# A change to a kernel

A Trainium2 kernel in Tile for eight cores. Each change is traced through the code before it is run; then its result is given, and at the end why.

## The reference

~~~python
import numpy as np
import jax
import jax.numpy as jnp
def _softmax(x, axis=-1):
    return jax.nn.softmax(x, axis=axis)
def _gelu(x):
    return jax.nn.gelu(x, approximate=True)
def _silu(x):
    return jax.nn.silu(x)
def _sigmoid(x):
    return jax.nn.sigmoid(x)
def _layernorm(x, axis=-1, eps=1e-05):
    m = jnp.mean(x, axis=axis, keepdims=True)
    v = jnp.var(x, axis=axis, keepdims=True)
    return (x - m) / jnp.sqrt(v + eps)
def _scatter_add(tgt, idx, src, axis=0):
    return tgt.at[idx].add(src)
def _segment_sum(src, seg, n):
    return jax.ops.segment_sum(src, seg, n)
kernel_name = 'mk_flamingo_gated_d1_seqx_r8_f744bf'
def setup_float32(seed: int=0):
    np.random.seed(seed)
    _w = jnp.asarray
    def _rec_inputs():
        import jax
        import jax.numpy as jnp
        _rk = jax.random.key(0)
        x = 7.22e-05 + 1 * jax.random.normal(jax.random.fold_in(_rk, 1), (32, 128, 128), jnp.float32)
        _lenS = 128 - jax.random.randint(jax.random.fold_in(_rk, 7), (32,), 0, max(1, 128 // 4) + 1, jnp.int32)
        _lenS2 = 128 - jax.random.randint(jax.random.fold_in(_rk, 8), (32,), 0, max(1, 128 // 4) + 1, jnp.int32)
        _ctx_1024P = jax.random.normal(jax.random.fold_in(_rk, 11), (32, 16, 128), jnp.float32)
        _ctx_1024c = jax.random.dirichlet(jax.random.fold_in(_rk, 511), 0.3 * jnp.ones((16,), jnp.float32), (32, 128))
        _ctx_1024t = jnp.einsum('bsk,bkd->bsd', _ctx_1024c, _ctx_1024P)
        _ctx_1024t = _ctx_1024t * jax.lax.rsqrt(jnp.mean(jnp.square(_ctx_1024t)) + 1e-12) * 0.953939
        ctx_1024 = 4.13588e-05 + 0.999923 * (_ctx_1024t + 0.3 * jax.random.normal(jax.random.fold_in(_rk, 611), (32, 128, 128), jnp.float32))
        _g = jax.random.normal(jax.random.fold_in(_rk, 9001), (2, 1), jnp.float32)
        _g = jnp.sign(_g) * jnp.maximum(jnp.abs(_g), 1.0) + (_g == 0) * 1.0
        g_xattn = _g[0]
        g_ffn = _g[1]
        return (x, ctx_1024, g_xattn, g_ffn)
    x, ctx_1024, g_xattn, g_ffn = _rec_inputs()
    def _L0_xattn_setup():
        import jax, jax.numpy as jnp
        import numpy as np
        D_MODEL = 128
        H = 16
        D_K = D_MODEL // H
        key = jax.random.key(0)
        ks = jax.random.split(key, 8)
        B, S = (4, 256)
        q = jax.random.normal(ks[0], (B, S, D_MODEL), dtype=jnp.float32)
        k = jax.random.normal(ks[1], (B, S, D_MODEL), dtype=jnp.float32)
        v = jax.random.normal(ks[2], (B, S, D_MODEL), dtype=jnp.float32)
        scale = 1.0 / np.sqrt(D_MODEL)
        W_q = jax.random.normal(ks[3], (H, D_MODEL, D_K), dtype=jnp.float32) * scale
        W_k = jax.random.normal(ks[4], (H, D_MODEL, D_K), dtype=jnp.float32) * scale
        W_v = jax.random.normal(ks[5], (H, D_MODEL, D_K), dtype=jnp.float32) * scale
        W_o = jax.random.normal(ks[6], (D_MODEL, H * D_K), dtype=jnp.float32) * scale
        b_o = jax.random.normal(ks[7], (D_MODEL,), dtype=jnp.float32) * 0.01
        return {'q': q, 'k': k, 'v': v, 'W_q': W_q, 'W_k': W_k, 'W_v': W_v, 'W_o': W_o, 'b_o': b_o}
    _L0_xattn_all = _L0_xattn_setup()
    _L0_xattn_in = {k: v for k, v in _L0_xattn_all.items() if k in ('W_q', 'W_k', 'W_v', 'W_o', 'b_o')}
    del _L0_xattn_all
    def _L0_ffn_setup():
        import jax, jax.numpy as jnp
        import numpy as np
        EMB = 128
        FF = 4 * EMB
        def _ternary(w):
            scale = jnp.maximum(jnp.mean(jnp.abs(w)), 1e-08)
            w_t = jnp.clip(jnp.round(w / scale), -1.0, 1.0)
            return w + jax.lax.stop_gradient(w_t - w)
        key = jax.random.key(0)
        kx, k1, k2, kb1, kb2 = jax.random.split(key, 5)
        x = jax.random.normal(kx, (4, 256, EMB), dtype=jnp.float32)
        lim1 = 1.0 / np.sqrt(EMB)
        lim2 = 1.0 / np.sqrt(FF)
        W1 = jax.random.uniform(k1, (FF, EMB), jnp.float32, -lim1, lim1)
        b1 = jax.random.uniform(kb1, (FF,), jnp.float32, -lim1, lim1)
        W2 = jax.random.uniform(k2, (EMB, FF), jnp.float32, -lim2, lim2)
        b2 = jax.random.uniform(kb2, (EMB,), jnp.float32, -lim2, lim2)
        return {'x': x, 'W1': W1, 'b1': b1, 'W2': W2, 'b2': b2}
    _L0_ffn_all = _L0_ffn_setup()
    _L0_ffn_in = {k: v for k, v in _L0_ffn_all.items() if k in ('W1', 'b1', 'W2', 'b2')}
    del _L0_ffn_all
    return {'x': x, 'ctx_1024': ctx_1024, 'g_xattn': g_xattn, 'g_ffn': g_ffn, 'L0_xattn_W_q': _L0_xattn_in['W_q'], 'L0_xattn_W_k': _L0_xattn_in['W_k'], 'L0_xattn_W_v': _L0_xattn_in['W_v'], 'L0_xattn_W_o': _L0_xattn_in['W_o'], 'L0_xattn_b_o': _L0_xattn_in['b_o'], 'L0_ffn_W1': _L0_ffn_in['W1'], 'L0_ffn_b1': _L0_ffn_in['b1'], 'L0_ffn_W2': _L0_ffn_in['W2'], 'L0_ffn_b2': _L0_ffn_in['b2']}
def reference_float32(x, ctx_1024, g_xattn, g_ffn, L0_xattn_W_q, L0_xattn_W_k, L0_xattn_W_v, L0_xattn_W_o, L0_xattn_b_o, L0_ffn_W1, L0_ffn_b1, L0_ffn_W2, L0_ffn_b2):
    import jax
    import jax.numpy as jnp
    def _L0_xattn_ref(q, k, v, W_q, W_k, W_v, W_o, b_o):
        import jax, jax.numpy as jnp
        import numpy as np
        D_MODEL = 128
        H = 16
        D_K = D_MODEL // H
        qh = jnp.einsum('bsd,hdk->hbsk', q, W_q)
        kh = jnp.einsum('bsd,hdk->hbsk', k, W_k)
        vh = jnp.einsum('bsd,hdk->hbsk', v, W_v)
        scores = jnp.einsum('hbsk,hbtk->hbst', qh, kh) / jnp.sqrt(jnp.asarray(D_K, qh.dtype))
        attn = jax.nn.softmax(scores, axis=-1)
        out = jnp.einsum('hbst,hbtk->hbsk', attn, vh)
        out = jnp.transpose(out, (1, 2, 0, 3)).reshape(q.shape[0], q.shape[1], H * D_K)
        return out @ W_o.T + b_o
    def _L0_ffn_ref(x, W1, b1, W2, b2):
        import jax, jax.numpy as jnp
        import numpy as np
        EMB = 128
        FF = 4 * EMB
        def _ternary(w):
            scale = jnp.maximum(jnp.mean(jnp.abs(w)), 1e-08)
            w_t = jnp.clip(jnp.round(w / scale), -1.0, 1.0)
            return w + jax.lax.stop_gradient(w_t - w)
        h = jnp.einsum('bsd,fd->bsf', x, _ternary(W1)) + b1
        h = jax.nn.gelu(h, approximate=False)
        out = jnp.einsum('bsf,df->bsd', h, _ternary(W2)) + b2
        return out
    x = x + jnp.tanh(g_xattn[0]) * _L0_xattn_ref(_layernorm(x, axis=-1), ctx_1024, ctx_1024, L0_xattn_W_q, L0_xattn_W_k, L0_xattn_W_v, L0_xattn_W_o, L0_xattn_b_o)
    x = x + jnp.tanh(g_ffn[0]) * _L0_ffn_ref(_layernorm(x, axis=-1), L0_ffn_W1, L0_ffn_b1, L0_ffn_W2, L0_ffn_b2)
    return x
_drawn_inputs = setup_float32
def setup_float32(seed=0):
    import zlib
    import numpy as np
    out = dict(_drawn_inputs(seed))
    spreads = {}
    factors = {'L0_xattn_b_o': 7.742, 'L0_ffn_b1': 8.0, 'L0_ffn_b2': 200.0}
    for name, (base, spread) in spreads.items():
        noise = np.random.default_rng([zlib.crc32(name.encode()), seed]).standard_normal(out[name].shape)
        drawn = base * np.exp(spread * noise) if base else spread * noise
        out[name] = jnp.asarray(drawn.astype(out[name].dtype))
    for name, factor in factors.items():
        out[name] = (out[name] * factor).astype(out[name].dtype)
    return out
def setup_inputs():
    return {k: jnp.asarray(v).astype(jnp.bfloat16) for k, v in setup_float32(0).items()}
def reference(**inputs):
    out = reference_float32(**{k: v.astype(jnp.float32) for k, v in inputs.items()})
    return jax.tree.map(lambda v: v.astype(jnp.bfloat16), out)
~~~

## The kernel

This version passes the check below.

~~~python
import contextlib
import concourse.bass as bass
import concourse.tile as tile
from concourse import mybir
from concourse.libnrt import get_dma_mask_from_physical, logical_to_physical_core_id
BF16 = mybir.dt.bfloat16
F32 = mybir.dt.float32
ACT = mybir.ActivationFunctionType
ALU = mybir.AluOpType
AX = mybir.AxisListType
NB = 4
S = 128
D = 128
H = 16
DK = 8
EPS = 1e-5
SCALE = 1.0 / 8.0**0.5
ORDER = """
    mf nident bn0 m4 sel4 aggr0 eps0 ctr rstd0 wtr ccopy qapply0 bn1 1 qtr0 wcopy bn2 aggr1 aggr2
    wsum0 eps1 3 kmm0 bn3 kmm1 rstd1 qcopy0 aggr3 vmm kcopy0 eps2 qmm0 qmm0b tanh qapply1 rstd2
    qmaska qmask0 qmaskb vcopy wsum1 qapply3 14 scores0 kcopy1 qtr1 wthrmm1 exp0 qapply2 qcopy1
    wthr1 qmm1 scores1 bog qmask1 w2negb obase0 qtr2 exp1 pv0 qcopy2 scores2 w2posb qmm2 wotr exp2
    scores3 woprep qmask2 w2nega pv1 exp3 recip0 scores4 w2posa norm0 qmask3 pv2 exp4 pv3 scores5
    recip1 norm1 otr0 wthrmm0 exp5 ocopy0 scores6 wthr0 w1pos omm0 otr1 pv4 w1neg keep0 pv5 exp6
    ocopy1 scores7 lbn0 recip2 laggr0 norm2 obase1 leps0 omm1 exp7 otr2 pv6 lrstd0 ocopy2 obase2
    recip3a omm2 norm3a lbn2 table pv7 lbn1 wback0 laggr2 recip3b leps2 norm3 lrstd2 laggr1 obase3
    leps1 lapply0 otr3 wback1 wout0 lrstd1 lapply2 ltr0 ocopy3 fb0 lapply1 wout1 ltr2 omm3 lcopy0
    fb1 lbn3 keep1 f10 keep2 lcopy2 laggr3 ltr1 keep3 fb2 leps3 gelu0 lcopy1 fb3 lrstd3 f11 f20
    lapply3 gelu1 f12 fin0 ltr3 gelu2 lcopy3 f21 f13 fin1 f22 gelu3 fin2 f23 fin3
"""
def input_shard_spec():
    eight = ("core_a", "core_b", "hbm")
    return {"x": (eight, None, None), "ctx_1024": (eight, None, None)}
def kernel(tc: tile.TileContext, ins: dict, outs: list) -> None:
    nc = tc.nc
    x, ctx = ins["x"], ins["ctx_1024"]
    out = outs[0]
    Pool = mybir.EngineType.Pool
    SP = mybir.EngineType.SP
    PE, DVE, ACTE = mybir.EngineType.PE, mybir.EngineType.DVE, mybir.EngineType.Activation
    with (
        tc.sbuf_pool(name="const", bufs=1) as const,
        tc.sbuf_pool(name="work", bufs=2) as work,
        tc.psum_pool(name="ps_m", bufs=2) as ps_m,
        tc.psum_pool(name="ps_1", bufs=1) as ps_1,
        contextlib.ExitStack() as stack,
        tc.manual_schedule(engines={PE, DVE, ACTE, Pool, SP}),
    ):
        pools = {"s": stack.enter_context(tc.psum_pool(name="ps_s", bufs=2))}
        ps_s = pools["s"]
        def late_bank(shape, name):
            if "t" not in pools:
                stack.close()
                pools["t"] = stack.enter_context(tc.psum_pool(name="ps_t", bufs=4))
            return pools["t"].tile(shape, F32, name=name, tag="t")
        def bank(shape, dt, name):
            return ps_m.tile(shape, dt, name=name, tag="m")
        xr = const.tile([S, NB, D], BF16, name="xr")
        cr = const.tile([128, 4, D], BF16, name="cr")
        wqkv = const.tile([128, D * DK], BF16, name="wqkv")
        w3 = [ins[f"L0_xattn_W_{n}"].rearrange("h d k -> h (d k)") for n in "qkv"]
        gt = const.tile([128, 2], BF16, name="gt")
        w1n = const.tile([128, 4, D], BF16, name="w1n")
        w2n = const.tile([128, 512], BF16, name="w2n")
        won = const.tile([128, 128], BF16, name="won")
        bo = const.tile([1, 128], BF16, name="bo")
        bias = const.tile([128, 3, 128], BF16, name="bias")
        ones = const.tile([128, 128], BF16, name="ones")
        nc.vector.memset(ones[:], 1.0)
        warm = const.tile([128, 1], F32, name="warm")
        nc.vector.memset(warm[:], 0.0)
        nc.scalar.activation(warm[:], warm[:], ACT.Exp)
        nhalf = const.tile([128, NB], F32, name="nhalf")
        nc.vector.memset(nhalf[:], -0.5)
        onesf = const.tile([128, 128], F32, name="onesf")
        nc.vector.memset(onesf[:], 1.0)
        nc.vector.memset(wqkv[32:64, :], 0.0)
        nc.vector.memset(wqkv[64:128, :], 0.0)
        nc.vector.memset(bias[:], 0.0)
        nc.gpsimd.dma_start(out=cr[:], in_=ctx.rearrange("b (q i) d -> (b q) i d", i=4))
        nc.sync.dma_start(out=xr[:, 0, :], in_=x[0])
        nc.sync.dma_start(out=wqkv[0:16, :], in_=w3[0])
        nc.sync.dma_start(out=wqkv[16:32, :], in_=w3[1])
        nc.sync.dma_start(out=wqkv[32:48, :], in_=w3[2])
        nc.sync.dma_start(out=xr[:, 1:NB, :], in_=x[1:NB].rearrange("b s d -> s b d"))
        nc.sync.dma_start(out=w1n[:], in_=ins["L0_ffn_W1"].rearrange("(c p) d -> p c d", p=128))
        nc.sync.dma_start(out=w2n[:], in_=ins["L0_ffn_W2"][:, :])
        nc.sync.dma_start(out=won[:], in_=ins["L0_xattn_W_o"][:, :])
        nc.sync.dma_start(out=gt[:, 0:1], in_=ins["g_xattn"][:].partition_broadcast(128))
        nc.sync.dma_start(out=gt[:, 1:2], in_=ins["g_ffn"][:].partition_broadcast(128))
        nc.sync.dma_start(out=bo[:], in_=ins["L0_xattn_b_o"][:].unsqueeze(0))
        nc.sync.dma_start(out=bias[0:4, 0, :], in_=ins["L0_ffn_b1"][:].rearrange("(c p) -> c p", c=4))
        nc.sync.dma_start(out=bias[0:1, 1, :], in_=ins["L0_ffn_b2"][:].unsqueeze(0))
        ident = const.tile([128, 128], BF16, name="ident")
        nc.gpsimd.affine_select(
            out=ident[:], in_=ones[:], compare_op=ALU.is_equal, fill=0.0,
            base=0, pattern=[[-1, 128]], channel_multiplier=1,
        )
        mk = const.tile([128, 4, 4], BF16, name="mk")
        nc.gpsimd.affine_select(
            out=mk[:], in_=ones[:, 0:16].rearrange("p (j g) -> p j g", j=4), compare_op=ALU.is_ge, fill=0.0,
            base=0, pattern=[[-8, 4], [-32, 4]], channel_multiplier=1,
        )
        nc.gpsimd.affine_select(
            out=mk[:], in_=mk[:], compare_op=ALU.is_ge, fill=0.0,
            base=7, pattern=[[8, 4], [32, 4]], channel_multiplier=-1,
        )
        mf = const.tile([128, 4], F32, name="mf")
        m4 = const.tile([128, 4, S], BF16, name="m4")
        sel4 = const.tile([128, 4, 128], BF16, name="sel4")
        vau = const.tile([128, NB, H, DK + 1], BF16, name="vau")
        spare = ps_s.tile([128, 2, 512], F32, name="spare", tag="s")
        def spin(n):
            for _ in range(n):
                nc.tensor.matmul(spare[:, 0, 0:128], ones[:], ones[:], start=True, stop=True)
        st1 = const.tile([128, NB, 6], F32, name="st1")
        mv1 = const.tile([128, NB, 2], F32, name="mv1")
        rs1 = const.tile([128, NB], F32, name="rs1")
        xn = const.tile([128, NB, D], BF16, name="xn")
        qbd = [const.tile([128, 4, S], BF16, name=f"qbd{b}") for b in range(NB)]
        def bn(st, src, b):
            nc.vector.bn_stats(st[:, b, :], src[:, b, :])
        def aggr(st, mv, b):
            nc.vector.bn_aggr(mv[:, b, :], st[:, b, :])
        def eps(mv, lo, hi):
            nc.vector.tensor_scalar(out=mv[:, lo:hi, 1], in0=mv[:, lo:hi, 1], scalar1=EPS, scalar2=None, op0=ALU.add)
        def rstd(rs, mv, lo, hi):
            nc.gpsimd.tensor_tensor(out=rs[:, lo:hi], in0=mv[:, lo:hi, 1], in1=nhalf[:, lo:hi], op=ALU.pow)
        def ln_apply(dst, src, b, mv, rs, eng=None):
            (eng or nc.vector).tensor_scalar(
                out=dst, in0=src, scalar1=mv[:, b, 0:1], scalar2=rs[:, b : b + 1],
                op0=ALU.subtract, op1=ALU.mult,
            )
        def tr(src, name):
            p = bank([128, 128], BF16, name)
            nc.tensor.transpose(p[:], src, ident[:])
            return p
        pairs = {0: (0,), 1: (1,), 2: (2, 3)}
        xnT = [const.tile([128, len(p), S], BF16, name=f"xnT{b}") for b, p in pairs.items()]
        qs = {}
        def q_apply(b, eng=None):
            ln_apply(xn[:, b, :], xr[:, b, :], b, mv1, rs1, eng)
        def q_tr(b):
            qs[b] = bank([128, len(pairs[b]), S], BF16, "pxt")
            for i, bb in enumerate(pairs[b]):
                nc.tensor.transpose(qs[b][:, i, :], xn[:, bb, :], ident[:])
        def q_copy(b):
            nc.vector.tensor_copy(xnT[b][:], qs[b][:])
        def q_mm(b):
            qs[b] = bank([128, len(pairs[b]), S], F32, "pq")
            nc.tensor.matmul(qs[b][:], wt[0], xnT[b][:], start=True, stop=True)
        def q_mask(b, lo=0, hi=4):
            q, i = (qs[2], b - 2) if b > 1 else (qs[b], 0)
            nc.vector.tensor_tensor(
                out=qbd[b][:, lo:hi], in0=q[:, i].unsqueeze(1).to_broadcast([128, hi - lo, S]), in1=m4[:, lo:hi],
                op=ALU.mult,
            )
        wt3 = const.tile([128, 3, H, DK], BF16, name="wt3")
        wt = [wt3[:, i].rearrange("d h k -> d (h k)") for i in range(3)]
        def chunk_mask():
            nc.vector.tensor_copy(m4[:], mf[:].unsqueeze(2).to_broadcast([128, 4, S]))
        pT = const.tile([128, NB, H, S], BF16, name="pT")
        x1 = const.tile([128, NB, D], F32, name="x1")
        rec = const.tile([128, NB, H], F32, name="rec")
        units = {}
        def scores(u):
            b, gg = divmod(u, 2)
            ps = ps_s.tile([128, 2, 4, S], F32, name="ps", tag="s")
            units[u] = ps
            if u:
                nc.tensor.matmul(ps[:, 0, 0:2], ones[:], m4[:, 0:2], start=True, stop=True)
            for i in range(2):
                g = 2 * gg + i
                nc.tensor.matmul(
                    ps[:, i], kT[32 * g : 32 * g + 32, b, :], qbd[b][32 * g : 32 * g + 32, :, :], start=True, stop=True
                )
        def expu(u):
            b, gg = divmod(u, 2)
            nc.scalar.activation(
                pT[:, b, 8 * gg : 8 * gg + 8, :], units.pop(u)[:].rearrange("t i j s -> t (i j) s"), ACT.Exp, scale=SCALE
            )
        def pv_unit(u):
            b, gg = divmod(u, 2)
            for h in range(8 * gg, 8 * gg + 8):
                nc.tensor.matmul(po[:, b % 2, h, :], pT[:, b, h, :], vau[:, b, h, :], start=True, stop=True)
        os_ = [const.tile([128, H, DK], BF16, name=f"o{b}") for b in range(NB)]
        def recip(b, lo=0, hi=H):
            nc.vector.reciprocal(rec[:, b, lo:hi], po[:, b % 2, lo:hi, DK])
        def norm(b, lo=0, hi=H):
            nc.vector.tensor_tensor(
                out=os_[b][:, lo:hi, :], in0=po[:, b % 2, lo:hi, 0:DK],
                in1=rec[:, b, lo:hi].unsqueeze(2).to_broadcast([128, hi - lo, DK]), op=ALU.mult,
            )
        oT = [const.tile([128, 128], BF16, name=f"oT{b}") for b in range(NB)]
        ot = {}
        def o_base(b):
            nc.tensor.matmul(x1p[b], ident[:], xr[:, b, :], start=True, stop=False)
            nc.tensor.matmul(x1p[b], ones[:], bias[:, 2, :], start=False, stop=False)
        def o_tr(b):
            ot[b] = tr(os_[b][:].rearrange("s h k -> s (h k)"), "pot")
        def o_copy(b):
            nc.vector.tensor_copy(oT[b][:], ot[b][:])
        def o_mm(b):
            nc.tensor.matmul(x1p[b], oT[b][:], woT[:], start=False, stop=True)
        st2 = const.tile([128, NB, 6], F32, name="st2")
        mv2 = const.tile([128, NB, 2], F32, name="mv2")
        rs2 = const.tile([128, NB], F32, name="rs2")
        mine = [const.tile([128, D], BF16, name=f"mine{b}") for b in range(NB)]
        xT2 = [const.tile([128, S], BF16, name=f"xT2{b}") for b in range(NB)]
        hid = {}
        xn2 = [const.tile([128, D], BF16, name=f"xn2{b}") for b in range(NB)]
        f1t = {}
        def l_apply(b):
            ln_apply(xn2[b][:], x1p[b], b, mv2, rs2)
        def l_tr(b):
            f1t[b] = tr(xn2[b][:], "pxt2")
        def l_copy(b):
            nc.vector.tensor_copy(xT2[b][:], f1t[b][:])
        def keep(b):
            nc.scalar.copy(x1[:, b, :], x1p[b])
        def fb(b):
            hid[b] = late_bank([128, 4, S], "ph")[:]
            nc.tensor.matmul(hid[b], bias[:, 0, :], sel4[:], start=True, stop=False)
        def f1(b):
            for c in range(4):
                nc.tensor.matmul(hid[b][:, c, :], w1T[:, c, :], xT2[b][:], start=False, stop=c == 3)
        def gelu(b):
            hT = const.tile([128, 4, S], BF16, name=f"hT{b}")
            nc.scalar.activation(hT[:], hid[b], ACT.Gelu)
            hid[b] = hT
        def f2(b):
            pf = bank([128, D], F32, "pf")
            nc.tensor.matmul(pf[:], ones[:], bias[:, 1, :], start=True, stop=False)
            for c in range(4):
                nc.tensor.matmul(pf[:], hid[b][:, c, :], w2T[:, c, :], start=False, stop=c == 3)
            hid[b] = pf
        def fin(b):
            nc.vector.scalar_tensor_tensor(
                out=mine[b][:], in0=hid[b][:], scalar=tg[:, 1:2], in1=x1[:, b, :], op0=ALU.mult, op1=ALU.add
            )
        wn = [w1n[:].rearrange("p c d -> p (c d)"), w2n[:]]
        rsum = const.tile([128, 2], F32, name="rsum")
        wabs = const.tile([128, 512], BF16, name="wabs")
        th = const.tile([128, 2], F32, name="th")
        nth = const.tile([128, 2], F32, name="nth")
        wT = [const.tile([128, 4, 128], BF16, name=f"wT{i}") for i in range(2)]
        w1T, w2T = wT
        pos = [const.tile([128, 512], BF16, name=f"pos{i}") for i in range(2)]
        neg = [const.tile([128, 512], BF16, name=f"neg{i}") for i in range(2)]
        nident = const.tile([128, 128], BF16, name="nident")
        def w_sum(i):
            nc.scalar.activation(wabs[:], wn[i], ACT.Abs, accum_out=rsum[:, i : i + 1])
        def w_thr_mm(i):
            qs["t"] = bank([128, 1], F32, "pth")
            nc.tensor.matmul(qs["t"][:], onesf[:], rsum[:, i : i + 1], start=True, stop=True)
        def w_thr(i):
            c = slice(i, i + 1)
            nc.vector.tensor_scalar(
                out=th[:, c], in0=qs["t"][:], scalar1=0.5 / 65536.0, scalar2=0.5e-8, op0=ALU.mult, op1=ALU.max
            )
            nc.vector.tensor_scalar(out=nth[:, c], in0=th[:, c], scalar1=-1.0, scalar2=None, op0=ALU.mult)
        def w_pos(i, eng, lo=0, hi=512):
            eng.tensor_scalar(out=pos[i][:, lo:hi], in0=wn[i][:, lo:hi], scalar1=th[:, i : i + 1], scalar2=None, op0=ALU.is_gt)
        def w_neg(i, eng, lo=0, hi=512):
            eng.tensor_scalar(out=neg[i][:, lo:hi], in0=wn[i][:, lo:hi], scalar1=nth[:, i : i + 1], scalar2=None, op0=ALU.is_lt)
        tg = const.tile([128, 2], F32, name="tg")
        woT = const.tile([128, 128], BF16, name="woT")
        def wo_tr():
            qs["o"] = tr(won[:], "pwo")
        def wo_prep():
            nc.vector.tensor_scalar(out=woT[:], in0=qs["o"][:], scalar1=tg[:, 0:1], scalar2=None, op0=ALU.mult)
        def bog():
            nc.vector.tensor_scalar(out=bias[0:1, 2, :], in0=bo[:], scalar1=tg[0:1, 0:1], scalar2=None, op0=ALU.mult)
        V, G = nc.vector, nc.gpsimd
        cxT = const.tile([128, NB, 4, 32], BF16, name="cxT")
        cxf = cxT[:].rearrange("d b i q -> d (b i q)")
        kT = const.tile([128, NB, S], BF16, name="kT")
        pbank = ps_1.tile([128, 512], F32, name="po", tag="po")
        po = pbank[:, 0 : 2 * H * (DK + 1)].rearrange("p (a h k) -> p a h k", a=2, h=H)
        xbank = ps_1.tile([128, NB, D], F32, name="x1p", tag="x1")
        x1p = [xbank[:, 0], xbank[:, 1], xbank[:, 2], pbank[:, 320:448]]
        hold = {}
        def bn2(b):
            nc.vector.bn_stats(st2[:, b, :], x1p[b])
        def wtr():
            hold["wt"] = pbank[:, 0:192].bitcast(BF16).rearrange("p (k w) -> p k w", w=48)
            v = wqkv[:].rearrange("w (d k) -> w k d", k=DK)
            for k in range(DK):
                nc.tensor.transpose(hold["wt"][:, k, :], v[:, k, :], ident[:, 0:48])
        def wcopy():
            nc.scalar.copy(wt3[:], hold.pop("wt").rearrange("d k (w h) -> d w h k", w=3))
        def ctr():
            hold["c"] = xbank[:].rearrange("p b d -> p (b d)")[:, 0:256].bitcast(BF16).rearrange("p (i c) -> p i c", i=4)
            for i in range(4):
                nc.tensor.transpose(hold["c"][:, i, :], cr[:, i, :], ident[:])
        def ccopy():
            nc.scalar.copy(cxT[:], hold.pop("c").rearrange("d i (b q) -> d b i q", q=32))
        def kmm(part):
            if part == 0:
                nc.tensor.matmul(xbank[:, 0], wt[1], cxf[:, 0:S], start=True, stop=True)
            else:
                hold["k"] = ps_s.tile([128, NB - 1, S], F32, name="pk", tag="s")
                nc.tensor.matmul(hold["k"][:], wt[1], cxf[:, S:], start=True, stop=True)
        def kcopy(part):
            if part == 0:
                nc.scalar.copy(kT[:, 0], xbank[:, 0])
            else:
                nc.vector.tensor_copy(kT[:, 1:NB], hold["k"][:])
        def qmm0b():
            nc.tensor.matmul(pbank[:, 320:448], wt[0], xnT[0][:, 0], start=True, stop=True)
        def qmask0b(j):
            nc.scalar.mul(qbd[0][:, j, :], pbank[:, 320:448], mf[:, j : j + 1])
        def vmm():
            hold["v"] = bank([128, NB, H, DK], F32, "pv")
            for b in range(NB):
                nc.tensor.matmul(
                    hold["v"][:, b].rearrange("t h k -> t (h k)"), cxf[:, S * b : S * b + S], wt[2], start=True, stop=True
                )
        def vcopy():
            nc.vector.tensor_copy(vau[:, :, :, 0:DK], hold["v"][:])
        def do_sel4():
            nc.gpsimd.affine_select(
                out=sel4[:], in_=ones[:].unsqueeze(1).to_broadcast([128, 4, 128]), compare_op=ALU.is_equal, fill=0.0,
                base=0, pattern=[[-1, 4], [0, 128]], channel_multiplier=1,
            )
        def w_back(i):
            hold["w", i] = late_bank([128, 4, 128], "pwt")
            for c in range(4):
                cs = slice(c * 128, c * 128 + 128)
                nc.tensor.matmul(hold["w", i][:, c, :], pos[i][:, cs], ident[:], start=True, stop=False)
                nc.tensor.matmul(hold["w", i][:, c, :], neg[i][:, cs], nident[:], start=False, stop=True)
        steps = {
            "mf": lambda: nc.vector.tensor_reduce(mf[:], mk[:], AX.X, ALU.add),
            "m4": chunk_mask,
            "ctr": ctr, "ccopy": ccopy, "vmm": vmm, "vcopy": vcopy, "sel4": do_sel4, "bog": bog,
            "nident": lambda: nc.gpsimd.tensor_scalar(out=nident[:], in0=ident[:], scalar1=-1.0, scalar2=None, op0=ALU.mult),
            "tanh": lambda: nc.scalar.activation(tg[:], gt[:], ACT.Tanh),
            "wotr": wo_tr, "woprep": wo_prep,
            "w1pos": lambda: w_pos(0, V), "w1neg": lambda: w_neg(0, V),
            "w2posa": lambda: w_pos(1, G, 0, 256), "w2posb": lambda: w_pos(1, G, 256, 512),
            "w2nega": lambda: w_neg(1, G, 0, 256), "w2negb": lambda: w_neg(1, G, 256, 512),
            "recip3a": lambda: recip(3, 0, 8), "norm3a": lambda: norm(3, 0, 8),
            "recip3b": lambda: recip(3, 8, H),
            "table": lambda: nc.scalar.activation(warm[:], warm[:], ACT.Gelu),
            "qmaska": lambda: qmask0b(2), "qmaskb": lambda: qmask0b(3), "qmm0b": qmm0b, "wtr": wtr, "wcopy": wcopy,
        }
        for i in range(2):
            steps |= {
                f"kmm{i}": lambda i=i: kmm(i), f"kcopy{i}": lambda i=i: kcopy(i),
                f"wsum{i}": lambda i=i: w_sum(i), f"wthrmm{i}": lambda i=i: w_thr_mm(i), f"wthr{i}": lambda i=i: w_thr(i),
                f"wback{i}": lambda i=i: w_back(i),
                f"wout{i}": lambda i=i: nc.scalar.copy(wT[i][:], hold["w", i][:]),
            }
        for lo, hi in ((0, 1), (1, 2), (2, 4)):
            steps[f"eps{lo}"] = lambda lo=lo, hi=hi: eps(mv1, lo, hi)
            steps[f"rstd{lo}"] = lambda lo=lo, hi=hi: rstd(rs1, mv1, lo, hi)
        for b in range(NB):
            steps |= {
                f"bn{b}": lambda b=b: bn(st1, xr, b), f"aggr{b}": lambda b=b: aggr(st1, mv1, b),
                f"qapply{b}": lambda b=b: q_apply(b, V if b < 2 else G),
                f"qtr{b}": lambda b=b: q_tr(b), f"qcopy{b}": lambda b=b: q_copy(b), f"qmm{b}": lambda b=b: q_mm(b),
                f"qmask{b}": lambda b=b: q_mask(b, 0, 2 if b == 0 else 4),
                f"recip{b}": lambda b=b: recip(b), f"norm{b}": lambda b=b: norm(b, 8 if b == 3 else 0, H),
                f"otr{b}": lambda b=b: o_tr(b), f"ocopy{b}": lambda b=b: o_copy(b),
                f"obase{b}": lambda b=b: o_base(b), f"omm{b}": lambda b=b: o_mm(b),
                f"lbn{b}": lambda b=b: bn2(b), f"laggr{b}": lambda b=b: aggr(st2, mv2, b),
                f"leps{b}": lambda b=b: eps(mv2, b, b + 1), f"lrstd{b}": lambda b=b: rstd(rs2, mv2, b, b + 1),
                f"lapply{b}": lambda b=b: l_apply(b), f"ltr{b}": lambda b=b: l_tr(b), f"lcopy{b}": lambda b=b: l_copy(b),
                f"keep{b}": lambda b=b: keep(b), f"fb{b}": lambda b=b: fb(b), f"f1{b}": lambda b=b: f1(b),
                f"gelu{b}": lambda b=b: gelu(b), f"f2{b}": lambda b=b: f2(b), f"fin{b}": lambda b=b: fin(b),
            }
        for u in range(2 * NB):
            steps |= {
                f"scores{u}": lambda u=u: scores(u), f"exp{u}": lambda u=u: expu(u), f"pv{u}": lambda u=u: pv_unit(u),
            }
        nc.gpsimd.memset(vau[:, :, :, DK : DK + 1], 1.0)
        spin(20)
        for name in ORDER.split():
            if name.isdigit():
                spin(int(name))
            else:
                steps[name]()
        gat = [nc.dram_tensor(f"gat{b}", [8, S, D], BF16) for b in range(NB)]
        ov = out.rearrange("(r b) s d -> b r (s d)", b=NB)
        with tc.collective(
            replica_groups=[list(range(8))], shared_outs=[e[:] for e in gat], sems=NB
        ) as cc:
            for arm in tc.SwitchCoreId([Pool, SP], n=128):
                phys = int(arm) % 128
                rank = arm.logical % 8
                base = arm.logical - rank
                p_of = [logical_to_physical_core_id(base + r, arm.node_id_4) for r in range(8)]
                if rank == 0:
                    cc.wait_entry_barrier(synchronizes=[gat[NB - 1][:]])
                    for b in range(NB):
                        nc.sync.dma_start(out=out[b], in_=mine[b][:])
                        cc.wait_inc(
                            cc.sems[b],
                            sum(get_dma_mask_from_physical(p_of[r], phys).bit_count() for r in range(1, 8)),
                            acquire=[gat[b][:]],
                        )
                        nc.sync.dma_start(out=ov[b, 1:8], in_=gat[b][1:8].rearrange("r s d -> r (s d)"))
                else:
                    for b in range(NB):
                        cc.remote_dma(
                            gat[b][rank], mine[b][:], remote_sem=cc.sems[b],
                            pid=p_of[0] % 8, routing_id=arm.pa.rid,
                            dma_engine_mask=get_dma_mask_from_physical(phys, p_of[0]),
                        )
~~~

## The check

Each version is built for the chip and then run in the instruction-level simulator with its race detector on. The run must end, and the outputs must be finite and agree with the reference within bounds. A version can fail by a data race, a semaphore race, a deadlock, NaN or inf, wrong values, a read of memory that it has not written, or a refusal by the build. The simulator fills memory that was never written with NaN and refuses most reads of bytes that still belong to an earlier tile. Tile gives a tile its slot at its first write; tiles of one tag take their slots in the order in which the code first writes them, while other ready work may be reordered; a deadlock over slots is found when the kernel is built.

## Change 1, to the kernel above

~~~diff
--- before.py
+++ after.py
@@ -15,18 +15,19 @@
 DK = 8
 EPS = 1e-5
 SCALE = 1.0 / 8.0**0.5
+WSUM_ACT = (False, True)
 ORDER = """
-    mf nident bn0 m4 sel4 aggr0 eps0 ctr rstd0 wtr ccopy qapply0 bn1 1 qtr0 wcopy bn2 aggr1 aggr2
-    wsum0 eps1 3 kmm0 bn3 kmm1 rstd1 qcopy0 aggr3 vmm kcopy0 eps2 qmm0 qmm0b tanh qapply1 rstd2
-    qmaska qmask0 qmaskb vcopy wsum1 qapply3 14 scores0 kcopy1 qtr1 wthrmm1 exp0 qapply2 qcopy1
-    wthr1 qmm1 scores1 bog qmask1 w2negb obase0 qtr2 exp1 pv0 qcopy2 scores2 w2posb qmm2 wotr exp2
-    scores3 woprep qmask2 w2nega pv1 exp3 recip0 scores4 w2posa norm0 qmask3 pv2 exp4 pv3 scores5
-    recip1 norm1 otr0 wthrmm0 exp5 ocopy0 scores6 wthr0 w1pos omm0 otr1 pv4 w1neg keep0 pv5 exp6
-    ocopy1 scores7 lbn0 recip2 laggr0 norm2 obase1 leps0 omm1 exp7 otr2 pv6 lrstd0 ocopy2 obase2
-    recip3a omm2 norm3a lbn2 table pv7 lbn1 wback0 laggr2 recip3b leps2 norm3 lrstd2 laggr1 obase3
-    leps1 lapply0 otr3 wback1 wout0 lrstd1 lapply2 ltr0 ocopy3 fb0 lapply1 wout1 ltr2 omm3 lcopy0
-    fb1 lbn3 keep1 f10 keep2 lcopy2 laggr3 ltr1 keep3 fb2 leps3 gelu0 lcopy1 fb3 lrstd3 f11 f20
-    lapply3 gelu1 f12 fin0 ltr3 gelu2 lcopy3 f21 f13 fin1 f22 gelu3 fin2 f23 fin3
+    mf bn0 sel4 aggr0 m4 eps0 rstd0 1 wtr qapply0 wcopy bn1 2 qtr0 wotr bn2 qcopy0 1 kmm0 aggr1 bn3
+    qmm0 eps1 qmm0b aggr2 kcopy0 kmm1 qmask0 tanh rstd1 qmaska aggr3 qmaskb woprep eps2 qapply1
+    kcopy1 9 scores0 rstd2 wsum0 qtr1 vmm wsum1 qcopy1 qapply3 vcopy 3 qmm1 scores1 exp0 qout1
+    qapply2 wthrmm0 qmask1 wthrmm1 wthr0 exp1 wthr1 bog pv0 w1neg qtr2 scores2 w1pos w2posb qcopy2
+    w1tern pv1 exp2 qmm2 scores3 recip0 w2nega qout2 norm0 qmask2 otr0 obase0 exp3 pv2 ocopy0 w2negb
+    qmask3 scores4 omm0 obase1 w2ternb exp4 scores5 lbn0 laggr0 leps0 pv3 exp5 lrstd0 scores6 recip1
+    norm1 w2posa lapply0 otr1 pv4 exp6 ocopy1 ltr0 pv5 lcopy0 omm1 scores7 w2terna recip2 lbn1 norm2
+    keep1 laggr1 keep0 otr2 pv6 leps1 exp7 ocopy2 obase2 lrstd1 recip3a omm2 norm3a lbn2 table
+    laggr2 pv7 lapply1 fb0 leps2 recip3b lrstd2 fb1 norm3 fb2 ltr1 lapply2 otr3 obase3 f10 ocopy3
+    lcopy1 keep2 omm3 gelu0 f11 lbn3 ltr2 fb3 laggr3 keep3 lcopy2 f20 gelu1 leps3 lrstd3 f12 fin0
+    f21 gelu2 lapply3 fin1 ltr3 f22 lcopy3 f13 fin2 gelu3 f23 fin3
 """
 def input_shard_spec():
     eight = ("core_a", "core_b", "hbm")
@@ -56,12 +57,12 @@
         def bank(shape, dt, name):
             return ps_m.tile(shape, dt, name=name, tag="m")
         xr = const.tile([S, NB, D], BF16, name="xr")
-        cr = const.tile([128, 4, D], BF16, name="cr")
+        cxf = const.tile([128, NB * S], BF16, name="cxf")
         wqkv = const.tile([128, D * DK], BF16, name="wqkv")
         w3 = [ins[f"L0_xattn_W_{n}"].rearrange("h d k -> h (d k)") for n in "qkv"]
         gt = const.tile([128, 2], BF16, name="gt")
-        w1n = const.tile([128, 4, D], BF16, name="w1n")
-        w2n = const.tile([128, 512], BF16, name="w2n")
+        w1n = const.tile([128, 512], BF16, name="w1n")
+        w2n = const.tile([128, D, 4], BF16, name="w2n")
         won = const.tile([128, 128], BF16, name="won")
         bo = const.tile([1, 128], BF16, name="bo")
         bias = const.tile([128, 3, 128], BF16, name="bias")
@@ -69,6 +70,7 @@
         nc.vector.memset(ones[:], 1.0)
         warm = const.tile([128, 1], F32, name="warm")
         nc.vector.memset(warm[:], 0.0)
+        nc.scalar.dma_start_transpose(out=cxf[:], in_=ctx.rearrange("b t d -> (b t) d"))
         nc.scalar.activation(warm[:], warm[:], ACT.Exp)
         nhalf = const.tile([128, NB], F32, name="nhalf")
         nc.vector.memset(nhalf[:], -0.5)
@@ -77,17 +79,18 @@
         nc.vector.memset(wqkv[32:64, :], 0.0)
         nc.vector.memset(wqkv[64:128, :], 0.0)
         nc.vector.memset(bias[:], 0.0)
-        nc.gpsimd.dma_start(out=cr[:], in_=ctx.rearrange("b (q i) d -> (b q) i d", i=4))
         nc.sync.dma_start(out=xr[:, 0, :], in_=x[0])
         nc.sync.dma_start(out=wqkv[0:16, :], in_=w3[0])
         nc.sync.dma_start(out=wqkv[16:32, :], in_=w3[1])
         nc.sync.dma_start(out=wqkv[32:48, :], in_=w3[2])
         nc.sync.dma_start(out=xr[:, 1:NB, :], in_=x[1:NB].rearrange("b s d -> s b d"))
-        nc.sync.dma_start(out=w1n[:], in_=ins["L0_ffn_W1"].rearrange("(c p) d -> p c d", p=128))
-        nc.sync.dma_start(out=w2n[:], in_=ins["L0_ffn_W2"][:, :])
         nc.sync.dma_start(out=won[:], in_=ins["L0_xattn_W_o"][:, :])
         nc.sync.dma_start(out=gt[:, 0:1], in_=ins["g_xattn"][:].partition_broadcast(128))
         nc.sync.dma_start(out=gt[:, 1:2], in_=ins["g_ffn"][:].partition_broadcast(128))
+        nc.sync.dma_start_transpose(out=w1n[:], in_=ins["L0_ffn_W1"][:, :])
+        nc.sync.dma_start_transpose(
+            out=w2n[:].rearrange("f d c -> f (d c)"), in_=ins["L0_ffn_W2"].rearrange("d (c f) -> (d c) f", c=4)
+        )
         nc.sync.dma_start(out=bo[:], in_=ins["L0_xattn_b_o"][:].unsqueeze(0))
         nc.sync.dma_start(out=bias[0:4, 0, :], in_=ins["L0_ffn_b1"][:].rearrange("(c p) -> c p", c=4))
         nc.sync.dma_start(out=bias[0:1, 1, :], in_=ins["L0_ffn_b2"][:].unsqueeze(0))
@@ -123,7 +126,7 @@
         def aggr(st, mv, b):
             nc.vector.bn_aggr(mv[:, b, :], st[:, b, :])
         def eps(mv, lo, hi):
-            nc.vector.tensor_scalar(out=mv[:, lo:hi, 1], in0=mv[:, lo:hi, 1], scalar1=EPS, scalar2=None, op0=ALU.add)
+            nc.gpsimd.tensor_scalar(out=mv[:, lo:hi, 1], in0=mv[:, lo:hi, 1], scalar1=EPS, scalar2=None, op0=ALU.add)
         def rstd(rs, mv, lo, hi):
             nc.gpsimd.tensor_tensor(out=rs[:, lo:hi], in0=mv[:, lo:hi, 1], in1=nhalf[:, lo:hi], op=ALU.pow)
         def ln_apply(dst, src, b, mv, rs, eng=None):
@@ -149,8 +152,11 @@
         def q_mm(b):
             qs[b] = bank([128, len(pairs[b]), S], F32, "pq")
             nc.tensor.matmul(qs[b][:], wt[0], xnT[b][:], start=True, stop=True)
+        qT = {b: const.tile([128, len(p), S], BF16, name=f"qT{b}") for b, p in pairs.items() if b}
+        def q_out(b):
+            nc.vector.tensor_copy(qT[b][:], qs[b][:])
         def q_mask(b, lo=0, hi=4):
-            q, i = (qs[2], b - 2) if b > 1 else (qs[b], 0)
+            q, i = (qs[0], 0) if b == 0 else (qT[1], 0) if b == 1 else (qT[2], b - 2)
             nc.vector.tensor_tensor(
                 out=qbd[b][:, lo:hi], in0=q[:, i].unsqueeze(1).to_broadcast([128, hi - lo, S]), in1=m4[:, lo:hi],
                 op=ALU.mult,
@@ -168,7 +174,8 @@
             ps = ps_s.tile([128, 2, 4, S], F32, name="ps", tag="s")
             units[u] = ps
             if u:
-                nc.tensor.matmul(ps[:, 0, 0:2], ones[:], m4[:, 0:2], start=True, stop=True)
+                n = 4 if u > 1 else 2
+                nc.tensor.matmul(ps[:, 0, 0:n], ones[:], m4[:, 0:n], start=True, stop=True)
             for i in range(2):
                 g = 2 * gg + i
                 nc.tensor.matmul(
@@ -238,31 +245,38 @@
             nc.vector.scalar_tensor_tensor(
                 out=mine[b][:], in0=hid[b][:], scalar=tg[:, 1:2], in1=x1[:, b, :], op0=ALU.mult, op1=ALU.add
             )
-        wn = [w1n[:].rearrange("p c d -> p (c d)"), w2n[:]]
+        wn = [w1n[:], w2n[:].rearrange("f d c -> f (d c)")]
         rsum = const.tile([128, 2], F32, name="rsum")
         wabs = const.tile([128, 512], BF16, name="wabs")
         th = const.tile([128, 2], F32, name="th")
-        nth = const.tile([128, 2], F32, name="nth")
         wT = [const.tile([128, 4, 128], BF16, name=f"wT{i}") for i in range(2)]
         w1T, w2T = wT
-        pos = [const.tile([128, 512], BF16, name=f"pos{i}") for i in range(2)]
-        neg = [const.tile([128, 512], BF16, name=f"neg{i}") for i in range(2)]
-        nident = const.tile([128, 128], BF16, name="nident")
-        def w_sum(i):
-            nc.scalar.activation(wabs[:], wn[i], ACT.Abs, accum_out=rsum[:, i : i + 1])
+        wsrc = [w1n[:].rearrange("d (c f) -> d c f", c=4), w2n[:].rearrange("f d c -> f c d")]
+        pos = [const.tile([128, 4, 128], BF16, name=f"pos{i}") for i in range(2)]
+        neg = [const.tile([128, 4, 128], BF16, name=f"neg{i}") for i in range(2)]
+        def w_sum(i, act):
+            if act:
+                nc.scalar.activation(wabs[:], wn[i], ACT.Abs, accum_out=rsum[:, i : i + 1])
+            else:
+                nc.vector.tensor_reduce(rsum[:, i : i + 1], wn[i], AX.X, ALU.add, apply_absolute_value=True)
         def w_thr_mm(i):
             qs["t"] = bank([128, 1], F32, "pth")
             nc.tensor.matmul(qs["t"][:], onesf[:], rsum[:, i : i + 1], start=True, stop=True)
         def w_thr(i):
-            c = slice(i, i + 1)
             nc.vector.tensor_scalar(
-                out=th[:, c], in0=qs["t"][:], scalar1=0.5 / 65536.0, scalar2=0.5e-8, op0=ALU.mult, op1=ALU.max
-            )
-            nc.vector.tensor_scalar(out=nth[:, c], in0=th[:, c], scalar1=-1.0, scalar2=None, op0=ALU.mult)
-        def w_pos(i, eng, lo=0, hi=512):
-            eng.tensor_scalar(out=pos[i][:, lo:hi], in0=wn[i][:, lo:hi], scalar1=th[:, i : i + 1], scalar2=None, op0=ALU.is_gt)
-        def w_neg(i, eng, lo=0, hi=512):
-            eng.tensor_scalar(out=neg[i][:, lo:hi], in0=wn[i][:, lo:hi], scalar1=nth[:, i : i + 1], scalar2=None, op0=ALU.is_lt)
+                out=th[:, i : i + 1], in0=qs["t"][:], scalar1=0.5 / 65536.0, scalar2=0.5e-8, op0=ALU.mult, op1=ALU.max
+            )
+        def w_pos(i, eng, lo=0, hi=4):
+            eng.tensor_scalar(
+                out=pos[i][:, lo:hi], in0=wsrc[i][:, lo:hi], scalar1=th[:, i : i + 1], scalar2=None, op0=ALU.is_gt
+            )
+        def w_neg(i, eng, lo=0, hi=4):
+            eng.tensor_scalar(
+                out=neg[i][:, lo:hi], in0=wsrc[i][:, lo:hi], scalar1=-1.0, scalar2=th[:, i : i + 1],
+                op0=ALU.mult, op1=ALU.is_gt,
+            )
+        def w_tern(i, eng, lo=0, hi=4):
+            eng.tensor_tensor(out=wT[i][:, lo:hi], in0=pos[i][:, lo:hi], in1=neg[i][:, lo:hi], op=ALU.subtract)
         tg = const.tile([128, 2], F32, name="tg")
         woT = const.tile([128, 128], BF16, name="woT")
         def wo_tr():
@@ -270,10 +284,8 @@
         def wo_prep():
             nc.vector.tensor_scalar(out=woT[:], in0=qs["o"][:], scalar1=tg[:, 0:1], scalar2=None, op0=ALU.mult)
         def bog():
-            nc.vector.tensor_scalar(out=bias[0:1, 2, :], in0=bo[:], scalar1=tg[0:1, 0:1], scalar2=None, op0=ALU.mult)
+            nc.gpsimd.tensor_scalar(out=bias[0:1, 2, :], in0=bo[:], scalar1=tg[0:1, 0:1], scalar2=None, op0=ALU.mult)
         V, G = nc.vector, nc.gpsimd
-        cxT = const.tile([128, NB, 4, 32], BF16, name="cxT")
-        cxf = cxT[:].rearrange("d b i q -> d (b i q)")
         kT = const.tile([128, NB, S], BF16, name="kT")
         pbank = ps_1.tile([128, 512], F32, name="po", tag="po")
         po = pbank[:, 0 : 2 * H * (DK + 1)].rearrange("p (a h k) -> p a h k", a=2, h=H)
@@ -289,12 +301,6 @@
                 nc.tensor.transpose(hold["wt"][:, k, :], v[:, k, :], ident[:, 0:48])
         def wcopy():
             nc.scalar.copy(wt3[:], hold.pop("wt").rearrange("d k (w h) -> d w h k", w=3))
-        def ctr():
-            hold["c"] = xbank[:].rearrange("p b d -> p (b d)")[:, 0:256].bitcast(BF16).rearrange("p (i c) -> p i c", i=4)
-            for i in range(4):
-                nc.tensor.transpose(hold["c"][:, i, :], cr[:, i, :], ident[:])
-        def ccopy():
-            nc.scalar.copy(cxT[:], hold.pop("c").rearrange("d i (b q) -> d b i q", q=32))
         def kmm(part):
             if part == 0:
                 nc.tensor.matmul(xbank[:, 0], wt[1], cxf[:, 0:S], start=True, stop=True)
@@ -305,7 +311,7 @@
             if part == 0:
                 nc.scalar.copy(kT[:, 0], xbank[:, 0])
             else:
-                nc.vector.tensor_copy(kT[:, 1:NB], hold["k"][:])
+                nc.scalar.copy(kT[:, 1:NB], hold["k"][:])
         def qmm0b():
             nc.tensor.matmul(pbank[:, 320:448], wt[0], xnT[0][:, 0], start=True, stop=True)
         def qmask0b(j):
@@ -323,22 +329,16 @@
                 out=sel4[:], in_=ones[:].unsqueeze(1).to_broadcast([128, 4, 128]), compare_op=ALU.is_equal, fill=0.0,
                 base=0, pattern=[[-1, 4], [0, 128]], channel_multiplier=1,
             )
-        def w_back(i):
-            hold["w", i] = late_bank([128, 4, 128], "pwt")
-            for c in range(4):
-                cs = slice(c * 128, c * 128 + 128)
-                nc.tensor.matmul(hold["w", i][:, c, :], pos[i][:, cs], ident[:], start=True, stop=False)
-                nc.tensor.matmul(hold["w", i][:, c, :], neg[i][:, cs], nident[:], start=False, stop=True)
         steps = {
             "mf": lambda: nc.vector.tensor_reduce(mf[:], mk[:], AX.X, ALU.add),
             "m4": chunk_mask,
-            "ctr": ctr, "ccopy": ccopy, "vmm": vmm, "vcopy": vcopy, "sel4": do_sel4, "bog": bog,
-            "nident": lambda: nc.gpsimd.tensor_scalar(out=nident[:], in0=ident[:], scalar1=-1.0, scalar2=None, op0=ALU.mult),
+            "vmm": vmm, "vcopy": vcopy, "sel4": do_sel4, "bog": bog,
             "tanh": lambda: nc.scalar.activation(tg[:], gt[:], ACT.Tanh),
             "wotr": wo_tr, "woprep": wo_prep,
-            "w1pos": lambda: w_pos(0, V), "w1neg": lambda: w_neg(0, V),
-            "w2posa": lambda: w_pos(1, G, 0, 256), "w2posb": lambda: w_pos(1, G, 256, 512),
-            "w2nega": lambda: w_neg(1, G, 0, 256), "w2negb": lambda: w_neg(1, G, 256, 512),
+            "w1pos": lambda: w_pos(0, V), "w1neg": lambda: w_neg(0, V), "w1tern": lambda: w_tern(0, V),
+            "w2posa": lambda: w_pos(1, G, 0, 2), "w2posb": lambda: w_pos(1, G, 2, 4),
+            "w2nega": lambda: w_neg(1, G, 0, 2), "w2negb": lambda: w_neg(1, G, 2, 4),
+            "w2terna": lambda: w_tern(1, G, 0, 2), "w2ternb": lambda: w_tern(1, G, 2, 4),
             "recip3a": lambda: recip(3, 0, 8), "norm3a": lambda: norm(3, 0, 8),
             "recip3b": lambda: recip(3, 8, H),
             "table": lambda: nc.scalar.activation(warm[:], warm[:], ACT.Gelu),
@@ -347,9 +347,7 @@
         for i in range(2):
             steps |= {
                 f"kmm{i}": lambda i=i: kmm(i), f"kcopy{i}": lambda i=i: kcopy(i),
-                f"wsum{i}": lambda i=i: w_sum(i), f"wthrmm{i}": lambda i=i: w_thr_mm(i), f"wthr{i}": lambda i=i: w_thr(i),
-                f"wback{i}": lambda i=i: w_back(i),
-                f"wout{i}": lambda i=i: nc.scalar.copy(wT[i][:], hold["w", i][:]),
+                f"wsum{i}": lambda i=i: w_sum(i, WSUM_ACT[i]), f"wthrmm{i}": lambda i=i: w_thr_mm(i), f"wthr{i}": lambda i=i: w_thr(i),
             }
         for lo, hi in ((0, 1), (1, 2), (2, 4)):
             steps[f"eps{lo}"] = lambda lo=lo, hi=hi: eps(mv1, lo, hi)
@@ -359,6 +357,7 @@
                 f"bn{b}": lambda b=b: bn(st1, xr, b), f"aggr{b}": lambda b=b: aggr(st1, mv1, b),
                 f"qapply{b}": lambda b=b: q_apply(b, V if b < 2 else G),
                 f"qtr{b}": lambda b=b: q_tr(b), f"qcopy{b}": lambda b=b: q_copy(b), f"qmm{b}": lambda b=b: q_mm(b),
+                f"qout{b}": lambda b=b: q_out(b),
                 f"qmask{b}": lambda b=b: q_mask(b, 0, 2 if b == 0 else 4),
                 f"recip{b}": lambda b=b: recip(b), f"norm{b}": lambda b=b: norm(b, 8 if b == 3 else 0, H),
                 f"otr{b}": lambda b=b: o_tr(b), f"ocopy{b}": lambda b=b: o_copy(b),
~~~

### Trace

1. The diff, hunk by hunk.
 - `WSUM_ACT` is added and `ORDER` is rewritten. `ctr`, `ccopy`, `nident`, `wback`, `wout` go; `qout1`, `qout2`, `w1tern`, `w2terna`, `w2ternb` come.
 - `cr`/`cxT` become one `cxf` [128,512]. `w1n` becomes [128,512] and `w2n` [128,128,4].
 - Loads: `ctx` by a transposing DMA on the ACT queue; W1 and W2 by transposing DMAs on SP.
 - `eps` and `bog` move to Pool, `kcopy1` to ACT.
 - `qT[1]`, `qT[2]` in SBUF; `q_mask` for b>0 reads them.
 - The filler matmul in `scores` covers 4 chunks for u>1.
 - Weights: `wsrc` views, 3-D `pos`/`neg`, `w_sum` with an engine choice, `nth` dropped, `w_tern` writes `wT`; `w_back` (tag "t") goes.
 - Step table follows.

2. Transposed loads. `ctx` as [512,128] gives `cxf[d, 128b+t]`, so `cxf[:, S*b:S*b+S]` is sequence b in both `kmm` and `vmm`, with keys and values in one order. `w1n[d, 128c+f]` = W1[128c+f, d], so `wsrc[0][d,c,f]` is the [d,f] stationary block that `f1` wants. W2 viewed as [(d c), f] is contiguous, and its transpose is `w2n[f,d,c]`; `wsrc[1]` is [f,c,d], as `f2` wants. Operands are 2-byte, the destination is SBUF, and the queues are ACT and SP. Does an ACT transpose beside SP transposes corrupt both? The Trainium skill says two streams must be serialized; Tile serializes transposing DMAs on different streams, which orders `cxf` against `w1n` and `w2n`.

3. Pool and ACT moves. `eps` on Pool uses `mv1`/`mv2`, `bog` uses `bo`, `tg`, `bias`: all SBUF, so the ban on Pool touching PSUM is not met. `bog` writes `bias[0:1,2,:]` before `obase0` in `ORDER`, after `tanh`. `kcopy1` reads PSUM on ACT, which the skill allows.

4. Tag "s", two slots of two banks. First writes: `spare` (spin 20), `pk` (kmm1), ps0 (scores0), ps1. The `3` in `vcopy 3 qmm1 scores1` spins on `spare` after `scores0`. Does `scores0` need the slot of `spare`, whose last use lies behind it on PE? `kcopy1` now precedes `9 scores0`, so `pk` is released by an ACT copy that needs data only from `kmm1`. The scheduler allocates from a free pool, so ps0 can take the slot of `pk`; `scores1` comes after the last spin and takes that of `spare`. scores2 waits for exp0, scores3 for exp1, and so on to scores7 after exp5; each exp comes earlier in `ORDER`. No cycle with a free pool.

5. Filler matmul. `ps[:,0,0:4]` is 4*128 = 512 fp32 columns, 2048 bytes, exactly one bank. It is overwritten by the i=0 scores matmul with start=True. `m4` is written before scores1.

6. Late banks. The first `late_bank` is now `fb0`, after `scores7` and `exp7`. There are four tiles, fb0 to fb3, in four slots; no reuse is needed.

7. The shared accumulator banks. In `xbank`: kmm0 and kcopy0, then obase0, omm0, obase1, omm1, obase2, omm2; each start=True in that bank follows the previous group's end. In `pbank`: wtr/wcopy, qmm0b with its two masks, pv units, then obase3 after pv7. Each pv matmul is a complete group, so clearing bits loses no sum.

8. Tag "m", two slots, in PE order with last reader: qtr0/qcopy0, wotr/woprep, qmm0/qmask0, qtr1/qcopy1, vmm/vcopy, qmm1/qout1, wthrmm0/?, wthrmm1/?, qtr2/qcopy2, qmm2/qout2, otr0/ocopy0. qmm0 waits for qcopy0, which precedes it; qtr1 needs a slot from woprep or qmask0, both earlier; vmm likewise. qtr2's `qapply2` and `qapply3` precede it, and `qout2` precedes qmask2 and qmask3. The threshold tiles need a closer look.

9. Which tile does each threshold read? `w_thr_mm(i)` does `qs["t"] = bank([128, 1], F32, "pth")` and multiplies `rsum[:, i : i + 1]` into it. `w_thr(i)` reads `in0=qs["t"][:]`. The key carries no i. The old order was `wthrmm1 exp0 qapply2 qcopy1 wthr1`, and much later `wthrmm0 exp5 ocopy0 scores6 wthr0`: one pair at a time. The new order is `wthrmm0 qmask1 wthrmm1 wthr0 exp1 wthr1`. The loop calls `steps[name]()` in that order:
 - wthrmm0: `qs["t"]` = tile A, sum of |W1|.
 - wthrmm1: `qs["t"]` = tile B, sum of |W2|.
 - wthr0: reads B, writes `th[:,0:1]`.
 - wthr1: reads B, writes `th[:,1:2]`.
 Tile A is never read. Semaphores cannot help, since the Python name is already rebound; the wrong operand is in the instruction.

10. Are the two sums equal, which would hide it? W1 is uniform in ±1/sqrt(128) = ±0.0884, mean |w| 0.0442, threshold 0.0221. W2 is uniform in ±1/sqrt(512) = ±0.0442, mean 0.0221, threshold 0.0110. Both have 65536 elements, so the 0.5/65536 factor does not compensate. `th[:,0:1]` is therefore about 0.0110 in place of 0.0221.

11. Effect. In `w_pos(0)` and `w_neg(0)`, weights with |w| between 0.0110 and 0.0221 become ±1 when the reference rounds them to 0: 12.5 % of them, about 16 of 128 per hidden unit. With layer-normalised inputs, each hidden pre-activation gains an error of standard deviation about 4 against a signal of about sqrt(96) = 9.8. This goes through gelu, 512 ternary W2 terms and a gate of at least tanh(1) = 0.76. The output error is far above rounding, and finite.

12. Remaining weight path. `neg` computes (-w) > th, the same set as w < -th. `w_tern` subtracts 0/1 values, exact in bf16. `w2ternb` follows `w2posb` and `w2negb`; `w2terna` follows `w2nega` and `w2posa`. All four chunks exist before f20. `w_sum(0)` on VectorE reduces absolute values along the free axis into fp32, `w_sum(1)` through ACT accumulation; both precede their matmuls. Nothing here changes the finding.

13. Weighing. The slot question of step 4 closes on the free pool and `kcopy1` preceding `scores0`; the two transposing queues close on Tile's serialization. The rebound `qs["t"]` is certain on every schedule: W1 is ternarised with W2's threshold. Nothing traced refuses the build, races, or makes NaN before that. The forecast is finite but wrong output.

Verdict before the run: it gives wrong values (chance of passing: 3 in 100).

### Result

The version gave wrong values.

~~~text
AssertionError: relative error 3.779372e-01 > 2e-2
assert 0.3779372227962753 < 0.02
~~~

## Trying a fix

Step 9 found this fault: `wthr0` reads the sum that `wthrmm1` left under `qs["t"]`. The relative error of 3.779372e-01 against the bound 2e-2 is the finite output error forecast in steps 10 and 11. Each threshold product needs its own key, which keeps the new `ORDER`.

~~~diff
--- before.py
+++ after.py
@@ -261,9 +261,9 @@
                 nc.vector.tensor_reduce(rsum[:, i : i + 1], wn[i], AX.X, ALU.add, apply_absolute_value=True)
         def w_thr_mm(i):
-            qs["t"] = bank([128, 1], F32, "pth")
-            nc.tensor.matmul(qs["t"][:], onesf[:], rsum[:, i : i + 1], start=True, stop=True)
+            qs["t", i] = bank([128, 1], F32, "pth")
+            nc.tensor.matmul(qs["t", i][:], onesf[:], rsum[:, i : i + 1], start=True, stop=True)
         def w_thr(i):
             nc.vector.tensor_scalar(
-                out=th[:, i : i + 1], in0=qs["t"][:], scalar1=0.5 / 65536.0, scalar2=0.5e-8, op0=ALU.mult, op1=ALU.max
+                out=th[:, i : i + 1], in0=qs["t", i][:], scalar1=0.5 / 65536.0, scalar2=0.5e-8, op0=ALU.mult, op1=ALU.max
             )
         def w_pos(i, eng, lo=0, hi=4):
~~~

`wthr0` now reads the sum of |W1| and `wthr1` that of |W2|. The new risk is tag "m" with two slots: both threshold tiles are live at once. `wthrmm0` follows `vcopy`, `wthrmm1` follows `qout1`, and `qtr2` comes after `wthr0` and `wthr1`, so no wait points forward. No tile is added. A second value error hidden by the first is possible, but the other rebound keys are read before they are rebound. Chance of passing: 93 in 100.

The patched version passed the check.

The patched version passed the check, which confirms that the shared key was the fault and that no second fault hid behind it there. It was not run on a chip. The patch cures the fault: each threshold reads its own sum, and the new `ORDER`, with both products ahead of `wthr0`, stays. It gives up no part of the change. The price is that both slots of tag "m" stay held until `wthr0`.

## Why change 1 failed

The deciding rule comes from the code: an operand is fixed when its step is traced, so a reader gets the tile that the key names at that moment. Before the change, order protected these lines, since each product's reader was traced before the next product. The wrong tile stands in the instruction, so a chip would compute the same wrong threshold (not run).

The trace in hindsight. The forecast was right. Step 9 decided it by replaying `ORDER` over the key, and step 10 ruled out that equal sums would hide it. Recounted, 0.0221 and 0.0110 hold, and (0.0221-0.0110)/0.0884 is about 12.5 %, 16 of 128.

Step 4 rested on the slot of `pk` being free for the first scores tile. The patched version keeps `ORDER` and those pool lines, and it was built and passed, so that doubt is settled for the build. The transposing loads of step 2 also stand unchanged in the patched version.

To carry over. When a change reorders named steps that hand tiles on through a Python dictionary, replay the new order and check that each key still names the intended tile when its reader is traced.
